# A change to a kernel

A Trainium2 kernel in raw Bass. Each change is traced through the code before it is run; then its result is given, and at the end why.

## The inputs

From the reference program:

~~~python
kernel_name = 'mk_xattn_ffn_d1_seqx_r4_c53b2c'
~~~

The reference program's inputs, by name, type and shape:

~~~text
x: float32 [4, 512, 512]
ctx_512: float32 [4, 512, 128]
L0_xattn_Wq: float32 [128, 128]
L0_xattn_Wk: float32 [128, 128]
L0_xattn_gamma_raw: float32 []
L0_ffn_w_gate: float32 [2048, 512]
L0_ffn_w_up: float32 [2048, 512]
L0_ffn_w_down: float32 [512, 2048]
~~~

## The kernel

This version passes the check below.

~~~python
from contextlib import ExitStack
import concourse.bass as bass
from concourse import mybir
P = 128
F32 = mybir.dt.float32
BF16 = mybir.dt.bfloat16
I32 = mybir.dt.int32
I8 = mybir.dt.int8
ALU = mybir.AluOpType
ACT = mybir.ActivationFunctionType
AX = mybir.AxisListType
RMAX = bass.bass_isa.ReduceOp.max
MAGIC = 12582912.0
BIG = 3.0e38
HEADS, TOP_K_RATIO = 4, 0.3
LN_EPS, RMS_EPS, Q_EPS = 1e-5, 1e-6, 1e-5
def build(nc, x, ctx_h, Wq, Wk, gamma_raw, w_gate, w_up, w_down, out):
    B, N, D = x.shape
    DM = ctx_h.shape[2]
    F = w_gate.shape[0]
    NT = N // P
    KD = D // P
    NU = F // 512
    KF = F // P
    TILES = B * NT
    GROUP = 2048
    K_TOP = max(1, int(N * TOP_K_RATIO))
    SIM_SCALE = 1.0 / (float(DM // HEADS) ** 0.5 * HEADS)
    AIM = K_TOP - 4.5
    START_Z = 0.525
    STEPS = (1 / 170, 1 / 250, 1 / 250, 1 / 500)
    LAST_STEP = 24
    LEAD = 10
    BISECTIONS = 300
    assert NT == 4 and DM == P and NU == 4 and N == D == 512
    with ExitStack() as stack:
        def sb(name, shape, dt=F32):
            return stack.enter_context(nc.sbuf_tensor(name, shape, dt))
        def ps(name, shape, dt=F32):
            return stack.enter_context(nc.psum_tensor(name, shape, dt))
        def sem(name):
            return stack.enter_context(nc.semaphore(name))
        X = sb("X", [P, B, NT, D])
        C = sb("C", [P, B, NT, DM])
        WgT = sb("WgT", [P, F // P, KD, P], BF16)
        WuT = sb("WuT", [P, F // P, KD, P], BF16)
        WdT = sb("WdT", [P, KF, D], BF16)
        identf = sb("identf", [P, P])
        onesf = sb("onesf", [P, P])
        wqk = sb("wqk", [P, 2, DM])
        M = sb("M", [P, DM])
        iota8 = sb("iota8", [P, 8])
        halfc = sb("halfc", [P, 8])
        gam = sb("gam", [P, 8])
        wsum = sb("wsum", [P, 3, 4])
        wm = sb("wm", [P, 3])
        ws = sb("ws", [P, 3])
        S0 = sb("S0", [P, 4 * GROUP])
        S1 = sb("S1", [P, 4 * GROUP])
        wq_b = sb("wq_b", [P, 2, GROUP], BF16)
        S0b = S0[:, :].bitcast(BF16)
        hq = S0b[:, 0:2 * F].rearrange("p (a f) -> p a f", a=2)
        hqT = S0b[:, 2 * F:4 * F].rearrange("p (a k m) -> p a k m", a=2, k=KF)
        junk_w = WdT[:, :, :].rearrange("p k d -> p (k d)").rearrange("p (g f) -> p g f", g=4)
        h = S1[:, 0:2 * F].rearrange("p (a f) -> p a f", a=2)
        yh = S1[:, 2 * F:3 * F]
        sg = S1[:, 3 * F:3 * F + 1024].rearrange("p (a f) -> p a f", a=2)
        junk_a = S1[:, 3 * F + 1024:4 * F].bitcast(I8).rearrange("p (a f) -> p a f", a=2)
        hT = sb("hT", [P, N])
        GT = sb("GT", [P, N])
        ROWS = [sb(f"rows{k}", [P, NT, N]) for k in range(2)]
        sig_a = sb("sig_a", [P, NT, N])
        sig_b = wq_b[:, :, :].rearrange("p a f -> p (a f)").bitcast(F32).rearrange("p (t n) -> p t n", t=NT)
        SIG = [sig_a, sig_a, sig_b, sig_a]
        mask = sb("mask", [P, N])
        below = sb("below", [P, N])
        junk_s = sb("junk_s", [P, NT, N], I8)
        qx = sb("qx", [P, NT, D], BF16)
        xqT = sb("xqT", [P, NT, KD, P], BF16)
        bnx = sb("bnx", [P, NT, 6])
        mvx = sb("mvx", [P, NT, 2])
        bns = sb("bns", [P, NT, 6])
        mvs = sb("mvs", [P, NT, 2])
        lnc = sb("lnc", [P, 4, NT])
        srch = sb("srch", [P, 8, NT])
        sd, nthr, thr_t, cs, c_fin, idx, thr, ptmp = (srch[:, k, :] for k in range(8))
        m8 = sb("m8", [P, NT, 8])
        pick = sb("pick", [P, NT, 8])
        miss = sb("miss", [P, 2])
        flag = sb("flag", [P, 2])
        brk = sb("brk", [P, 8])
        xs = sb("xs", [P, 12, NT])
        sumx, nmean, ssx, amx, var_x, rr, m_x, dx, inv_x, qsx, su_x = (xs[:, k, :] for k in range(11))
        gsc = sb("gsc", [P, 2, NT])
        usc = sb("usc", [P, 2, NT])
        su2 = sb("su2", [P, 2, NT])
        ssh = sb("ssh", [P, 4])
        am4 = sb("am4", [P, 4, NU])
        amh = sb("amh", [P, 4])
        hsc = sb("hsc", [P, 8])
        qh = sb("qh", [P, 4])
        dh = sb("dh", [P, 4])
        G = [ps(f"G{k}", [P, 512]) for k in range(2)]
        U = [ps(f"U{k}", [P, 512]) for k in range(2)]
        DN = ps("DN", [P, 512])
        AT = ps("AT", [P, 512])
        SIM = ps("SIM", [P, 512])
        TR = ps("TR", [P, 512])
        TRB = [TR, AT]
        s_small = sem("s_small")
        s_ctx = sem("s_ctx")
        s_xin = [sem(f"s_xin{k}") for k in range(B)]
        s_win = [[sem(f"s_win{w}_{g}") for g in range(4)] for w in range(3)]
        s_const = sem("s_const")
        s_wabs = sem("s_wabs")
        s_wtot = sem("s_wtot")
        s_wscale = sem("s_wscale")
        s_wy_act = sem("s_wy_act")
        s_wy_pool = sem("s_wy_pool")
        dve_step = sem("dve_step")
        s_wq = sem("s_wq")
        s_wtg = [sem(f"s_wtg{k}") for k in range(2)]
        s_m = sem("s_m")
        s_msb = sem("s_msb")
        s_gam = sem("s_gam")
        s_gamc = sem("s_gamc")
        ctxT_psum = sem("ctxT_psum")
        hT_ready = sem("hT_ready")
        gt_psum = sem("gt_psum")
        GT_ready = sem("GT_ready")
        sim_psum = sem("sim_psum")
        sim_ready = sem("sim_ready")
        sig_ready = sem("sig_ready")
        xstat = sem("xstat")
        simstat = sem("simstat")
        thr_act = sem("thr_act")
        thr_dve = sem("thr_dve")
        cnt_act = sem("cnt_act")
        miss_ready = sem("miss_ready")
        flag_ready = sem("flag_ready")
        a_ready = sem("a_ready")
        w_ready = sem("w_ready")
        aT_psum = sem("aT_psum")
        x1_ready = sem("x1_ready")
        xc_ready = sem("xc_ready")
        ssx_ready = sem("ssx_ready")
        amx_ready = sem("amx_ready")
        rr_ready = sem("rr_ready")
        qsx_ready = sem("qsx_ready")
        xcoef = sem("xcoef")
        yx_ready = sem("yx_ready")
        qx_ready = sem("qx_ready")
        xqT_ready = [sem(f"xqT_ready{k}") for k in range(NT)]
        g_psum = sem("g_psum")
        u_psum = sem("u_psum")
        silu_done = sem("silu_done")
        mul_done = sem("mul_done")
        ssh_ready = sem("ssh_ready")
        amh_ready = sem("amh_ready")
        hcoef = sem("hcoef")
        yh_ready = sem("yh_ready")
        hq_ready = sem("hq_ready")
        hqT_ready = [sem(f"hqT_ready{k}") for k in range(2)]
        down_psum = sem("down_psum")
        final_done = sem("final_done")
        s_out = sem("s_out")
        W_ORDER = [(0, 2, 1, 3), (2, 3, 0, 1), (0, 1, 2, 3)]
        STAGE = [S0, S1, S0]
        block = stack.enter_context(nc.Block())
        def attention_slot(attn, slot):
            for a in range(1, B):
                k = slot + LEAD - NU * NT * (a - 1)
                if 0 <= k <= LAST_STEP:
                    attn(a, k)
        @block.sync
        def _(sp):
            sp.dma_start(C[:, :, :, :], ctx_h.rearrange("b (t p) d -> p b t d", p=P)).then_inc(s_ctx, 16)
            sp.dma_start(wqk[:, 0, :], Wq).then_inc(s_small, 16)
            sp.dma_start(wqk[:, 1, :], Wk).then_inc(s_small, 16)
            sp.dma_start(gam[:, 0:1], gamma_raw.to_broadcast([P, 1])).then_inc(s_small, 16)
            sp.dma_start(X[:, 0], x[0].rearrange("(t p) d -> p t d", p=P)).then_inc(s_xin[0], 16)
            for w, src in ((0, w_gate), (1, w_up)):
                for g in range(4):
                    sp.dma_start(STAGE[w][:, g * GROUP:(g + 1) * GROUP].rearrange("p (c d) -> p c d", d=D),
                                 src[g * 512:(g + 1) * 512, :].rearrange("(c p) d -> p c d", p=P)
                                 ).then_inc(s_win[w][g], 16)
            for k in range(1, B):
                sp.dma_start(X[:, k], x[k].rearrange("(t p) d -> p t d", p=P)).then_inc(s_xin[k], 16)
            def w_transposes(w, dst):
                for m, g in enumerate(W_ORDER[w]):
                    n = 4 * w + m
                    sp.wait_ge(s_wq, n + 1)
                    if n >= 1:
                        sp.wait_ge(s_wtg[(n - 1) % 2], 16 * ((n - 1) // 2 + 1))
                    if w < 2:
                        o = dst[:, 4 * g:4 * g + 4].rearrange("p c k m -> p (c k) m")
                    else:
                        o = dst[:, :, g * P:(g + 1) * P]
                    sp.dma_start_transpose(o, wq_b[:, n % 2, :]).then_inc(s_wtg[n % 2], 16)
                    if w == 0:
                        sp.dma_start(S0[:, g * GROUP:(g + 1) * GROUP],
                                     w_down[g * P:(g + 1) * P, :]).then_inc(s_win[2][g], 16)
            def xq(a):
                for j in range(NT):
                    sp.wait_ge(qx_ready, NT * a + j + 1)
                    if a:
                        sp.wait_ge(u_psum, NU * (NT * (a - 1) + j + 1))
                    sp.dma_start_transpose(xqT[:, j], qx[:, j, :]).then_inc(xqT_ready[j], 16)
            def store(i):
                sp.wait_ge(final_done, i + 1)
                b, t = divmod(i, NT)
                sp.dma_start(out[b, t * P:(t + 1) * P, :], X[:, b, t, :]).then_inc(s_out, 16)
            w_transposes(0, WgT)
            w_transposes(1, WuT)
            xq(0)
            w_transposes(2, WdT)
            for i in range(TILES):
                if i % NT == NT - 2 and i + 2 < TILES:
                    xq(i // NT + 1)
                sp.wait_ge(hq_ready, i + 1)
                if i < 2:
                    sp.wait_ge(s_wq, 12)
                else:
                    sp.wait_ge(down_psum, i - 1)
                sp.dma_start_transpose(hqT[:, i % 2], hq[:, i % 2, :]).then_inc(hqT_ready[i % 2], 16)
                if i >= 2:
                    store(i - 2)
            store(TILES - 2)
            store(TILES - 1)
            sp.wait_ge(s_out, 16 * TILES)
        @block.tensor
        def _(pe):
            def pre(a):
                if a >= 2:
                    pe.wait_ge(x1_ready, NT * (a - 1))
                for j in range(NT):
                    last = nc.tensor.transpose(AT[:, j * P:(j + 1) * P], C[:, a, j, :], identf[:, :])
                last.then_inc(ctxT_psum, 1)
            def pre_g(a):
                pe.wait_ge(hT_ready, a + 1)
                nc.tensor.matmul(AT[:, :], M[:, :], hT[:, :], start=True, stop=True).then_inc(gt_psum, 1)
            def sims(a, js):
                for j in js:
                    if j == 0:
                        pe.wait_ge(GT_ready, a + 1)
                    if NT * a + j:
                        pe.wait_ge(sim_ready, NT * a + j)
                    nc.tensor.matmul(SIM[:, :], GT[:, j * P:(j + 1) * P], hT[:, :],
                                     start=True, stop=True).then_inc(sim_psum, 1)
            def a_transposes(a, js):
                pe.wait_ge(a_ready, NT * a + NT)
                for j in js:
                    if j == 1 and a + 1 < B:
                        pe.wait_ge(GT_ready, a + 2)
                    if NT * a + j >= 2:
                        pe.wait_ge(x1_ready, NT * a + j - 1)
                    for s in range(NT):
                        last = nc.tensor.transpose(TRB[j % 2][:, s * P:(s + 1) * P], SIG[a][:, s, j * P:(j + 1) * P],
                                                   identf[:, :])
                    last.then_inc(aT_psum, 1)
            def attn_mid(a, k):
                if k == 21:
                    a_transposes(a, (2, 3))
            def attn(a, k):
                if k < 4:
                    sims(a, (k,))
                elif k == 19:
                    a_transposes(a, (0, 1))
                elif k == 7 and a + 1 < B:
                    pre(a + 1)
                elif k == 9 and a + 1 < B:
                    pre_g(a + 1)
            def gate_up(i, n):
                b, t = divmod(i, NT)
                u = NU * i + n
                if n == 0:
                    pe.wait_ge(xqT_ready[t], 16 * (b + 1))
                if u >= 2:
                    pe.wait_ge(silu_done, u - 1)
                for k in range(KD):
                    last = nc.tensor.matmul(G[u % 2][:, :], xqT[:, t, k, :], WgT[:, 4 * n:4 * n + 4, k, :],
                                            start=(k == 0), stop=(k == KD - 1))
                last.then_inc(g_psum, 1)
                attention_slot(attn_mid, u)
                if u >= 2:
                    pe.wait_ge(mul_done, u - 1)
                for k in range(KD):
                    last = nc.tensor.matmul(U[u % 2][:, :], xqT[:, t, k, :], WuT[:, 4 * n:4 * n + 4, k, :],
                                            start=(k == 0), stop=(k == KD - 1))
                last.then_inc(u_psum, 1)
            def down(i):
                pe.wait_ge(hqT_ready[i % 2], 16 * (i // 2 + 1))
                if i:
                    pe.wait_ge(final_done, i)
                for k in range(KF):
                    last = nc.tensor.matmul(DN[:, :], hqT[:, i % 2, k, :], WdT[:, k, :],
                                            start=(k == 0), stop=(k == KF - 1))
                last.then_inc(down_psum, 1)
            pe.wait_ge(s_small, 48)
            pe.wait_ge(s_const, 5)
            nc.tensor.matmul(TR[:, 0:DM], wqk[:, 0, :], wqk[:, 1, :], start=True, stop=True).then_inc(s_m, 1)
            pe.wait_ge(s_ctx, 16)
            pre(0)
            pe.wait_ge(s_msb, 1)
            pre_g(0)
            sims(0, range(NT))
            def w_total(w):
                pe.wait_ge(s_wabs, 4 * (w + 1))
                if w:
                    pe.wait_ge(s_wscale, w)
                nc.tensor.matmul(DN[:, 0:4], onesf[:, :], wsum[:, w, :], start=True, stop=True).then_inc(s_wtot, 1)
            w_total(0)
            w_total(1)
            pre(1)
            pre_g(1)
            a_transposes(0, range(NT))
            sims(1, range(NT))
            w_total(2)
            pre(2)
            pre_g(2)
            pe.wait_ge(s_wtg[0], 16 * 4)
            pe.wait_ge(s_wtg[1], 16 * 4)
            for i in range(TILES):
                for n in range(NU):
                    gate_up(i, n)
                    if n == 2 and i >= 2:
                        if i == 2:
                            pe.wait_ge(s_wtg[0], 16 * 6)
                            pe.wait_ge(s_wtg[1], 16 * 6)
                        down(i - 2)
                    attention_slot(attn, NU * i + n)
            down(TILES - 2)
            down(TILES - 1)
        @block.scalar
        def _(act):
            A = nc.scalar.activation
            def evac_hT(a):
                act.wait_ge(ctxT_psum, a + 1)
                A(hT[:, :], AT[:, :], ACT.Copy).then_inc(hT_ready, 1)
            def evac_GT(a):
                act.wait_ge(gt_psum, a + 1)
                A(GT[:, :], AT[:, :], ACT.Copy).then_inc(GT_ready, 1)
            def sims(a, js):
                for j in js:
                    act.wait_ge(sim_psum, NT * a + j + 1)
                    if a >= 2:
                        act.wait_ge(qx_ready, NT * (a - 1))
                    if j == 0 and a in (1, 3):
                        act.wait_ge(aT_psum, NT * min(a, 2))
                        act.wait_ge(w_ready, NT * min(a, 2))
                    if j == 0 and a == 2:
                        act.wait_ge(s_wtg[0], 16 * 6)
                        act.wait_ge(s_wtg[1], 16 * 6)
                    A(ROWS[a % 2][:, j, :], SIM[:, :], ACT.Copy)
                    A(SIG[a][:, j, :], SIM[:, :], ACT.Tanh, scale=0.5).then_inc(sim_ready, 1)
            def counts(a, r):
                act.wait_ge(thr_act, 4 * a + r + 1)
                if a and r < 2:
                    act.wait_ge(ssx_ready, NT * a - (2 if a >= 2 and r == 0 else 0))
                for j in range(NT):
                    A(junk_s[:, j, :], ROWS[a % 2][:, j, :], ACT.Sign, bias=nthr[:, j:j + 1],
                      accum_out=cs[:, j:j + 1]).then_inc(cnt_act, 1)
            def x_squares(a, js):
                if 1 <= a < B - 1 and js[0] == 2:
                    act.wait_ge(cnt_act, NT * (4 * (a + 1) + 1))
                for j in js:
                    act.wait_ge(xc_ready, NT * a + j + 1)
                    A(junk_s[:, j, :], ROWS[a % 2][:, j, :], ACT.Square, accum_out=ssx[:, j:j + 1]).then_inc(ssx_ready, 1)
            def attn_first(a, k):
                if 1 <= k <= 4:
                    sims(a, (k - 1,))
                elif k == 8 and a + 1 < B:
                    evac_hT(a + 1)
                elif k == 10 and a + 1 < B:
                    evac_GT(a + 1)
            def attn(a, k):
                if k in (5, 7, 9, 11):
                    counts(a, (k - 5) // 2)
                elif k in (20, 22):
                    x_squares(a, (k - 20, k - 19))
            def silu(i, n):
                b, t = divmod(i, NT)
                u = NU * i + n
                act.wait_ge(g_psum, u + 1)
                if n == 0:
                    act.wait_ge(xcoef, b + 1)
                if u >= 2:
                    act.wait_ge(mul_done, u - 1)
                A(sg[:, u % 2, :], G[u % 2][:, :], ACT.Silu, scale=gsc[:, b % 2, t:t + 1]).then_inc(silu_done, 1)
            def squares(i):
                act.wait_ge(mul_done, NU * i + NU)
                if i >= 4:
                    act.wait_ge(hcoef, i - 3)
                A(junk_a[:, i % 2, :], h[:, i % 2, :], ACT.Square,
                  accum_out=ssh[:, i % 4:i % 4 + 1]).then_inc(ssh_ready, 1)
            def scale_h(i):
                act.wait_ge(hcoef, i + 1)
                if i:
                    act.wait_ge(hq_ready, i)
                A(yh, h[:, i % 2, :], ACT.Identity, bias=halfc[:, 3:4],
                  scale=qh[:, i % 4:i % 4 + 1]).then_inc(yh_ready, 1)
            def w_abs(w, groups):
                for g in groups:
                    act.wait_ge(s_win[w][g], 16)
                    A(junk_w[:, g, :], STAGE[w][:, g * GROUP:(g + 1) * GROUP], ACT.Abs,
                      accum_out=wsum[:, w, g:g + 1]).then_inc(s_wabs, 1)
            def w_scale(w, groups):
                act.wait_ge(s_wscale, w + 1)
                for g in groups:
                    seg = STAGE[w][:, g * GROUP:(g + 1) * GROUP]
                    A(seg, seg, ACT.Identity, bias=halfc[:, 3:4], scale=ws[:, w:w + 1]).then_inc(s_wy_act, 1)
            act.wait_ge(s_small, 48)
            A(gam[:, 1:2], gam[:, 0:1], ACT.Tanh, scale=0.5).then_inc(s_gam, 1)
            act.wait_ge(s_m, 1)
            A(M[:, :], TR[:, 0:DM], ACT.Copy, scale=SIM_SCALE).then_inc(s_msb, 1)
            evac_hT(0)
            evac_GT(0)
            sims(0, range(NT))
            act.wait_ge(s_const, 5)
            counts(0, 0)
            w_abs(0, (0, 1))
            counts(0, 1)
            w_scale(0, (0,))
            counts(0, 2)
            w_scale(0, (1,))
            w_abs(1, (0,))
            counts(0, 3)
            w_abs(1, (1,))
            w_scale(1, (0, 1))
            evac_hT(1)
            evac_GT(1)
            w_abs(2, (0, 1))
            sims(1, (0,))
            x_squares(0, (0, 1))
            sims(1, (1,))
            x_squares(0, (2, 3))
            sims(1, (2, 3))
            w_abs(2, (2, 3))
            counts(1, 0)
            evac_hT(2)
            counts(1, 1)
            for i in range(TILES):
                for n in range(NU):
                    attention_slot(attn_first, NU * i + n)
                    silu(i, n)
                    if i == 0 and n == 0:
                        counts(1, 2)
                    if n == 0 and i:
                        squares(i - 1)
                    if n == 2 and i:
                        scale_h(i - 1)
                    attention_slot(attn, NU * i + n)
            squares(TILES - 1)
            scale_h(TILES - 1)
        @block.vector
        def _(dve):
            V = nc.vector
            def sim_stats(a, js):
                for j in js:
                    dve.wait_ge(sim_ready, NT * a + j + 1)
                    V.bn_stats(bns[:, j, :], ROWS[a % 2][:, j, :])
                dve.drain()
                for j in js:
                    last = V.bn_aggr(mvs[:, j, :], bns[:, j, :])
                last.then_inc(simstat, 1)
            def x_stats(a, js):
                if js[0] == 0:
                    dve.wait_ge(s_xin[a], 16)
                for j in js:
                    V.bn_stats(bnx[:, j, :], X[:, a, j, :])
                dve.drain()
                for j in js:
                    last = V.bn_aggr(mvx[:, j, :], bnx[:, j, :])
                last.then_inc(xstat, 1)
            chain = [0]
            def mark(ins):
                ins.then_inc(dve_step, 1)
                chain[0] += 1
                return chain[0]
            def rank_count(a, j, t_col):
                return mark(V.tensor_scalar(mask[:, :], ROWS[a % 2][:, j, :], t_col, None, ALU.is_ge, ALU.add,
                                            accum_out=c_fin[:, j:j + 1]))
            def rank_below(a, j):
                return mark(V.scalar_tensor_tensor(below[:, :], mask[:, :], -BIG, ROWS[a % 2][:, j, :], ALU.mult, ALU.add))
            def rank_max(j):
                return mark(V.max(m8[:, j, :], below[:, :]))
            def rank(a, j, between):
                if j == 0:
                    dve.wait_ge(thr_dve, a + 1)
                n = rank_count(a, j, thr_t[:, j:j + 1])
                between()
                dve.wait_ge(dve_step, n)
                n = rank_below(a, j)
                dve.wait_ge(dve_step, n)
                rank_max(j)
            def note_misses(a):
                V.tensor_scalar(idx, c_fin, AIM, None, ALU.subtract)
                dve.drain()
                V.tensor_reduce(miss[:, 0:1], idx, AX.X, ALU.max, apply_absolute_value=True)
                dve.drain()
                V.tensor_scalar(miss[:, 1:2], miss[:, 0:1], 4.0, None, ALU.is_gt).then_inc(miss_ready, 1)
            def threshold(a):
                V.tensor_scalar(idx, c_fin, -1.0, float(K_TOP - 1), ALU.mult, ALU.add)
                dve.drain()
                V.tensor_scalar(idx, idx, 0.0, 7.0, ALU.max, ALU.min)
                dve.drain()
                for j in range(NT):
                    V.scalar_tensor_tensor(pick[:, j, :], iota8[:, :], idx[:, j:j + 1], m8[:, j, :],
                                           ALU.is_equal, ALU.mult)
                dve.drain()
                V.tensor_reduce(thr, pick[:, :, :], AX.X, ALU.add)
                dve.drain()
            def masked(a, js):
                for j in js:
                    dve.wait_ge(sig_ready, NT * a + j + 1)
                    V.scalar_tensor_tensor(SIG[a][:, j, :], ROWS[a % 2][:, j, :], thr[:, j:j + 1], SIG[a][:, j, :],
                                           ALU.is_ge, ALU.mult).then_inc(a_ready, 1)
            def x1(a, js):
                for j in js:
                    dve.wait_ge(w_ready, NT * a + j + 1)
                    dve.wait_ge(aT_psum, NT * a + j + 1)
                    V.scalar_tensor_tensor(X[:, a, j, :], TRB[j % 2][:, :], 1.0, X[:, a, j, :], ALU.mult, ALU.add,
                                           accum_out=sumx[:, j:j + 1]).then_inc(x1_ready, 1)
            def x_absmax(a, js):
                for j in js:
                    dve.wait_ge(xc_ready, NT * a + j + 1)
                    V.tensor_reduce(amx[:, j:j + 1], ROWS[a % 2][:, j, :], AX.X, ALU.max, apply_absolute_value=True)
                dve.drain()
            def x_coef(a):
                dve.wait_ge(rr_ready, a + 1)
                V.tensor_tensor(m_x, rr, amx, ALU.mult)
                dve.drain()
                V.tensor_scalar(dx, m_x, Q_EPS, 1.0 / 127.0, ALU.max, ALU.mult)
                dve.drain()
                V.reciprocal(inv_x, dx)
                dve.drain()
                V.tensor_tensor(qsx, rr, inv_x, ALU.mult).then_inc(qsx_ready, 1)
                V.tensor_scalar(gsc[:, a % 2, :], dx, wm[:, 0:1], None, ALU.mult)
                V.tensor_scalar(usc[:, a % 2, :], dx, wm[:, 1:2], None, ALU.mult)
                dve.drain()
                V.scalar_tensor_tensor(su2[:, a % 2, :], usc[:, a % 2, :], 1.0 / F, usc[:, a % 2, :],
                                       ALU.mult, ALU.mult).then_inc(xcoef, 1)
            def attn(a, k, between=None):
                if k in (3, 4):
                    sim_stats(a, (2 * k - 6, 2 * k - 5))
                elif k in (8, 9):
                    x_stats(a, (2 * k - 16, 2 * k - 15))
                elif k in (12, 13, 14, 15):
                    rank(a, k - 12, between or (lambda: None))
                    if k == 15:
                        dve.drain()
                        note_misses(a)
                elif k == 16:
                    general_path(a)
                    threshold(a)
                    masked(a, (0, 1))
                elif k == 17:
                    masked(a, (2, 3))
                elif k in (19, 21):
                    x1(a, (k - 19, k - 18))
                elif k in (20, 22):
                    x_absmax(a, (k - 20, k - 19))
                elif k == 23:
                    x_coef(a)
            def general_path(a):
                dve.wait_ge(flag_ready, a + 1)
                missed = dve.value_load(flag[0:1, 0:1].bitcast(I32))
                lo, hi, mid, c, up, dl, dr = (brk[:, k:k + 1] for k in range(7))
                with dve.If(missed != 0):
                    for j in range(NT):
                        V.tensor_reduce(lo, ROWS[a % 2][:, j, :], AX.X, ALU.min)
                        V.tensor_reduce(hi, ROWS[a % 2][:, j, :], AX.X, ALU.max)
                        V.tensor_reduce(dl, ROWS[a % 2][:, j, :], AX.X, ALU.max, apply_absolute_value=True)
                        dve.drain()
                        V.tensor_scalar(dl, dl, 1e-6, 1e-37, ALU.mult, ALU.add)
                        dve.drain()
                        V.tensor_tensor(hi, dl, hi, ALU.add)
                        dve.drain()
                        with dve.Fori(0, BISECTIONS):
                            V.tensor_scalar(dl, lo, 0.5, None, ALU.mult)
                            dve.drain()
                            V.scalar_tensor_tensor(mid, hi, 0.5, dl, ALU.mult, ALU.add)
                            dve.drain()
                            V.tensor_scalar(mask[:, :], ROWS[a % 2][:, j, :], mid, None, ALU.is_ge, ALU.add, accum_out=c)
                            dve.drain()
                            V.tensor_scalar(up, c, float(K_TOP), None, ALU.is_ge)
                            V.tensor_scalar(dr, c, float(K_TOP), None, ALU.is_lt)
                            dve.drain()
                            V.copy_predicated(lo, up.bitcast(I32), mid)
                            V.copy_predicated(hi, dr.bitcast(I32), mid)
                            dve.drain()
                        V.tensor_scalar(mask[:, :], ROWS[a % 2][:, j, :], hi, None, ALU.is_ge, ALU.add,
                                        accum_out=c_fin[:, j:j + 1])
                        dve.drain()
                        V.scalar_tensor_tensor(below[:, :], mask[:, :], -BIG, ROWS[a % 2][:, j, :], ALU.mult, ALU.add)
                        dve.drain()
                        V.max(m8[:, j, :], below[:, :])
                        dve.drain()
            def mul(i, n):
                u = NU * i + n
                dve.wait_ge(silu_done, u + 1)
                dve.wait_ge(u_psum, u + 1)
                if n == 0 and i >= 2:
                    dve.wait_ge(yh_ready, i - 1)
                V.tensor_tensor(h[:, i % 2, n * 512:(n + 1) * 512], U[u % 2][:, :], sg[:, u % 2, :],
                                ALU.mult).then_inc(mul_done, 1)
            def h_absmax(i, n):
                dve.wait_ge(mul_done, NU * i + n + 1)
                V.tensor_reduce(am4[:, i % 4, n:n + 1], h[:, i % 2, n * 512:(n + 1) * 512], AX.X, ALU.max,
                                apply_absolute_value=True)
                if n == NU - 1:
                    dve.drain()
                    V.tensor_reduce(amh[:, i % 4:i % 4 + 1], am4[:, i % 4, :], AX.X, ALU.max).then_inc(amh_ready, 1)
            def final(i):
                b, t = divmod(i, NT)
                dve.wait_ge(down_psum, i + 1)
                dve.wait_ge(hcoef, i + 1)
                V.scalar_tensor_tensor(X[:, b, t, :], DN[:, :], dh[:, i % 4:i % 4 + 1], X[:, b, t, :],
                                       ALU.mult, ALU.add).then_inc(final_done, 1)
            def w_scale(w):
                dve.wait_ge(s_wtot, w + 1)
                V.tensor_reduce(wm[:, w:w + 1], DN[:, 0:4], AX.X, ALU.add)
                dve.drain()
                V.tensor_scalar(wm[:, w:w + 1], wm[:, w:w + 1], 1.0 / (F * D), Q_EPS, ALU.mult, ALU.max)
                dve.drain()
                V.reciprocal(ws[:, w:w + 1], wm[:, w:w + 1]).then_inc(s_wscale, 1)
            w_done = [0]
            def w_abs(w, groups):
                for g in groups:
                    dve.wait_ge(s_win[w][g], 16)
                    V.tensor_reduce(wsum[:, w, g:g + 1], STAGE[w][:, g * GROUP:(g + 1) * GROUP], AX.X, ALU.add,
                                    apply_absolute_value=True).then_inc(s_wabs, 1)
            def w_quant(w, groups):
                for g in groups:
                    n = w_done[0]
                    w_done[0] += 1
                    if w < 2 and g < 2:
                        dve.wait_ge(s_wy_act, 2 * w + g + 1)
                    else:
                        dve.wait_ge(s_wy_pool, (2 * w + g - 1) if w < 2 else (4 + g + 1))
                    if n >= 2:
                        dve.wait_ge(s_wtg[n % 2], 16 * (n // 2))
                    V.tensor_scalar(wq_b[:, n % 2, :], STAGE[w][:, g * GROUP:(g + 1) * GROUP], -MAGIC, 1.0,
                                    ALU.add, ALU.min)
                    dve.drain()
                    V.tensor_scalar(wq_b[:, n % 2, :], wq_b[:, n % 2, :], -1.0, None, ALU.max).then_inc(s_wq, 1)
            attn(0, 3)
            attn(0, 4)
            attn(0, 8)
            attn(0, 9)
            w_abs(0, (2, 3))
            w_scale(0)
            w_quant(0, (0, 2, 1, 3))
            w_abs(1, (2, 3))
            for k in (12, 13, 14):
                attn(0, k)
            w_scale(1)
            attn(0, 15)
            w_quant(1, (2,))
            attn(0, 16)
            attn(0, 17)
            w_quant(1, (3, 0))
            attn(0, 19)
            attn(0, 21)
            w_quant(1, (1,))
            attn(0, 20)
            attn(0, 22)
            attn(1, 3)
            attn(0, 23)
            attn(1, 4)
            w_scale(2)
            attn(1, 8)
            attn(1, 9)
            for i in range(TILES):
                for n in range(NU):
                    u = NU * i + n
                    mul(i, n)
                    before = (lambda: h_absmax((u - 1) // NU, (u - 1) % NU)) if u else (lambda: None)
                    ranked = any(12 <= u + LEAD - NU * NT * (a - 1) < 16 for a in range(1, B))
                    if not ranked:
                        before()
                    if n == 3 and i >= 2:
                        final(i - 2)
                    attention_slot(lambda a, k: attn(a, k, before), u)
                    if u < 4:
                        w_quant(2, (u,))
            h_absmax(TILES - 1, NU - 1)
            final(TILES - 2)
            final(TILES - 1)
        @block.gpsimd
        def _(pool):
            G_ = nc.gpsimd
            rsq, root, recip = halfc[:, 0:1], halfc[:, 1:2], halfc[:, 2:3]
            def bc(col, n):
                return col.to_broadcast([P, n])
            G_.memset(identf[:, :], 0.0)
            G_.memset(onesf[:, :], 1.0).then_inc(s_const, 1)
            for k, v in enumerate((-0.5, 0.5, -1.0, MAGIC)):
                G_.memset(halfc[:, k:k + 1], v)
            for k in range(8):
                G_.memset(iota8[:, k:k + 1], float(k))
            pool.drain()
            G_.affine_select(out=identf[:, :], in_=identf[:, :], compare_op=ALU.not_equal, fill=1.0,
                             base=0, pattern=[[-1, P]], channel_multiplier=1).then_inc(s_const, 4)
            pool.wait_ge(s_gam, 1)
            G_.tensor_scalar(gam[:, 2:3], gam[:, 1:2], 0.125, 0.125, ALU.mult, ALU.add)
            G_.tensor_scalar(gam[:, 3:4], gam[:, 1:2], -0.5, 0.5, ALU.mult, ALU.add)
            pool.drain()
            def sigmoids(a, js):
                for j in js:
                    pool.wait_ge(sim_ready, NT * a + j + 1)
                    G_.tensor_scalar(SIG[a][:, j, :], SIG[a][:, j, :], gam[:, 2:3], gam[:, 2:3],
                                     ALU.mult, ALU.add).then_inc(sig_ready, 1)
            def first_threshold(a):
                pool.wait_ge(simstat, 2 * a + 2)
                G_.tensor_tensor(sd, mvs[:, :, 1], bc(root, NT), ALU.pow)
                pool.drain()
                G_.tensor_scalar(ptmp, sd, -START_Z, 0.0, ALU.mult, ALU.add)
                pool.drain()
                G_.tensor_tensor(nthr, ptmp, mvs[:, :, 0], ALU.subtract).then_inc(thr_act, 1)
            def update(a, r):
                pool.wait_ge(cnt_act, NT * (4 * a + r) + NT)
                g = STEPS[r] / 2
                G_.tensor_scalar(ptmp, cs, N - 2 * AIM, g, ALU.add, ALU.mult)
                pool.drain()
                G_.tensor_tensor(ptmp, ptmp, sd, ALU.mult)
                pool.drain()
                last = G_.tensor_tensor(nthr, nthr, ptmp, ALU.subtract)
                if r < 3:
                    last.then_inc(thr_act, 1)
                else:
                    pool.drain()
                    G_.tensor_scalar(thr_t, nthr, -1.0, 0.0, ALU.mult, ALU.add).then_inc(thr_dve, 1)
            def ln_coef(a):
                pool.wait_ge(xstat, 2 * a + 2)
                G_.tensor_scalar(lnc[:, 3, :], mvx[:, :, 1], LN_EPS, 1.0, ALU.add, ALU.mult)
                pool.drain()
                G_.tensor_tensor(lnc[:, 0, :], lnc[:, 3, :], bc(rsq, NT), ALU.pow)
                pool.drain()
                G_.tensor_scalar(lnc[:, 3, :], lnc[:, 0, :], gam[:, 3:4], 0.0, ALU.mult, ALU.add)
                pool.drain()
                G_.tensor_scalar(lnc[:, 1, :], lnc[:, 3, :], 1.0, 1.0, ALU.mult, ALU.add)
                G_.tensor_tensor(lnc[:, 2, :], lnc[:, 3, :], mvx[:, :, 0], ALU.mult)
                pool.drain()
                G_.tensor_scalar(lnc[:, 2, :], lnc[:, 2, :], -1.0, 0.0, ALU.mult, ALU.add)
                pool.drain()
            def lnx(a, js):
                for j in js:
                    G_.tensor_scalar(X[:, a, j, :], X[:, a, j, :], lnc[:, 1, j:j + 1], lnc[:, 2, j:j + 1],
                                     ALU.mult, ALU.add)
            def add_a(a, js):
                pool.drain()
                for j in js:
                    pool.wait_ge(a_ready, NT * a + j + 1)
                    G_.tensor_tensor(X[:, a, j, :], X[:, a, j, :], SIG[a][:, j, :], ALU.add).then_inc(w_ready, 1)
            def centre(a, js):
                for j in js:
                    pool.wait_ge(x1_ready, NT * a + j + 1)
                    G_.tensor_scalar(nmean[:, j:j + 1], sumx[:, j:j + 1], -1.0 / D, 0.0, ALU.mult, ALU.add)
                    pool.drain()
                    G_.tensor_scalar(ROWS[a % 2][:, j, :], X[:, a, j, :], nmean[:, j:j + 1], 1.0,
                                     ALU.add, ALU.mult).then_inc(xc_ready, 1)
            def x_rr(a):
                pool.wait_ge(ssx_ready, NT * a + NT)
                G_.tensor_scalar(var_x, ssx, (1.0 + RMS_EPS) / D, LN_EPS * RMS_EPS, ALU.mult, ALU.add)
                pool.drain()
                G_.tensor_tensor(rr, var_x, bc(rsq, NT), ALU.pow).then_inc(rr_ready, 1)
            def x_round(a, js):
                pool.wait_ge(qsx_ready, a + 1)
                for j in js:
                    G_.tensor_scalar(ROWS[a % 2][:, j, :], ROWS[a % 2][:, j, :], qsx[:, j:j + 1], MAGIC, ALU.mult, ALU.add)
                    pool.drain()
                    if a:
                        pool.wait_ge(xqT_ready[j], 16 * a)
                    G_.tensor_scalar(qx[:, j, :], ROWS[a % 2][:, j, :], -MAGIC, 1.0, ALU.add, ALU.mult).then_inc(qx_ready, 1)
            def any_miss(a):
                pool.wait_ge(miss_ready, a + 1)
                G_.partition_all_reduce(flag[:, 0:1], miss[:, 1:2], P, RMAX).then_inc(flag_ready, 1)
            def attn(a, k):
                if k == 4:
                    first_threshold(a)
                elif k in (5, 7, 9, 11):
                    update(a, (k - 5) // 2)
                elif k == 8:
                    sigmoids(a, (0, 1))
                elif k == 13:
                    sigmoids(a, (2, 3))
                elif k == 10:
                    ln_coef(a)
                elif k in (12, 14):
                    lnx(a, (k - 12, k - 11))
                elif k == 15:
                    any_miss(a)
                elif k in (16, 17):
                    add_a(a, (2 * k - 32, 2 * k - 31))
                elif k in (19, 21):
                    centre(a, (k - 19, k - 18))
                elif k == 22:
                    x_rr(a)
                elif k in (23, 24):
                    x_round(a, (2 * k - 46, 2 * k - 45))
            def h_coef(i):
                b, t = divmod(i, NT)
                c = i % 4
                su, su2f = usc[:, b % 2, t:t + 1], su2[:, b % 2, t:t + 1]
                v, r, sr, m, inv = (hsc[:, n:n + 1] for n in range(5))
                if t == 0:
                    pool.wait_ge(xcoef, b + 1)
                pool.wait_ge(ssh_ready, i + 1)
                G_.tensor_scalar(v, ssh[:, c:c + 1], su2f, RMS_EPS, ALU.mult, ALU.add)
                pool.drain()
                G_.tensor_tensor(r, v, rsq, ALU.pow)
                pool.drain()
                G_.tensor_tensor(sr, r, su, ALU.mult)
                pool.drain()
                pool.wait_ge(amh_ready, i + 1)
                G_.tensor_scalar(m, amh[:, c:c + 1], sr, Q_EPS, ALU.mult, ALU.max)
                pool.drain()
                G_.tensor_tensor(inv, m, recip, ALU.pow)
                if i >= 4:
                    pool.wait_ge(final_done, i - 3)
                G_.tensor_scalar(dh[:, c:c + 1], m, 1.0 / 127.0, wm[:, 2:3], ALU.mult, ALU.mult)
                pool.drain()
                G_.tensor_scalar(qh[:, c:c + 1], inv, sr, 127.0, ALU.mult, ALU.mult).then_inc(hcoef, 1)
            def h_round(i):
                pool.wait_ge(yh_ready, i + 1)
                if i >= 2:
                    pool.wait_ge(hqT_ready[i % 2], 16 * (i // 2))
                G_.tensor_scalar(hq[:, i % 2, :], yh, -MAGIC, 1.0, ALU.add, ALU.mult).then_inc(hq_ready, 1)
            def w_scale(w, groups):
                pool.wait_ge(s_wscale, w + 1)
                for g in groups:
                    seg = STAGE[w][:, g * GROUP:(g + 1) * GROUP]
                    G_.tensor_scalar(seg, seg, ws[:, w:w + 1], MAGIC, ALU.mult, ALU.add).then_inc(s_wy_pool, 1)
            attn(0, 4)
            attn(0, 8)
            attn(0, 5)
            w_scale(0, (2,))
            attn(0, 7)
            w_scale(0, (3,))
            attn(0, 9)
            attn(0, 13)
            attn(0, 10)
            attn(0, 12)
            attn(0, 11)
            attn(0, 14)
            w_scale(1, (2,))
            attn(0, 15)
            w_scale(1, (3,))
            for k in (16, 17, 19, 21, 22, 23, 24):
                attn(0, k)
            for k in (4, 5, 7):
                attn(1, k)
            w_scale(2, (0, 1))
            attn(1, 8)
            attn(1, 9)
            for i in range(TILES):
                for n in range(NU):
                    if n == 1 and i:
                        h_coef(i - 1)
                    if n == 3 and i:
                        if i == 1:
                            pool.wait_ge(s_wq, 9)
                        h_round(i - 1)
                    attention_slot(attn, NU * i + n)
                    if i == 0 and n < 2:
                        w_scale(2, (2 + n,))
            h_coef(TILES - 1)
            h_round(TILES - 1)
_INS = ["x", "ctx_512", "L0_xattn_Wq", "L0_xattn_Wk", "L0_xattn_gamma_raw", "L0_ffn_w_gate", "L0_ffn_w_up",
        "L0_ffn_w_down"]
def kernel(**inputs):
    import numpy as _np
    import concourse.bacc as _bacc
    from concourse import mybir as _mybir
    from concourse.bass_utils import run_bass_kernel_spmd as _run
    nc = _bacc.Bacc("TRN2", target_bir_lowering=False, num_devices=1)
    arrays, args = {}, []
    for name in _INS:
        a = _np.ascontiguousarray(inputs[name])
        if a.ndim == 0:
            a = a.reshape(1, 1)
        arrays[f"in_{name}"] = a
        args.append(nc.dram_tensor(f"in_{name}", a.shape, _mybir.dt.from_np(a.dtype), kind="ExternalInput").ap())
    shape = arrays["in_x"].shape
    args.append(nc.dram_tensor("out_0", shape, _mybir.dt.float32, kind="ExternalOutput").ap())
    build(nc, *args)
    r = _run(nc, [arrays], core_ids=[0])
    return r.results[0]["out_0"]
~~~

## The check

Each version is built for the chip and then run in the instruction-level simulator with its race detector on. The run must end, and the outputs must be finite and agree with the reference within bounds. A version can fail by a data race, a semaphore race, a deadlock, NaN or inf, wrong values, a read of memory that it has not written, or a refusal by the build. The simulator fills memory that was never written with NaN and refuses most reads of bytes that still belong to an earlier tile.

## Change 1, to the kernel above

~~~diff
--- before.py
+++ after.py
@@ -6,6 +6,7 @@
 BF16 = mybir.dt.bfloat16
 I32 = mybir.dt.int32
 I8 = mybir.dt.int8
+I16 = mybir.dt.int16
 ALU = mybir.AluOpType
 ACT = mybir.ActivationFunctionType
 AX = mybir.AxisListType
@@ -115,8 +116,6 @@
         s_wabs = sem("s_wabs")
         s_wtot = sem("s_wtot")
         s_wscale = sem("s_wscale")
-        s_wy_act = sem("s_wy_act")
-        s_wy_pool = sem("s_wy_pool")
         dve_step = sem("dve_step")
         s_wq = sem("s_wq")
         s_wtg = [sem(f"s_wtg{k}") for k in range(2)]
@@ -404,11 +403,6 @@
                     act.wait_ge(s_win[w][g], 16)
                     A(junk_w[:, g, :], STAGE[w][:, g * GROUP:(g + 1) * GROUP], ACT.Abs,
                       accum_out=wsum[:, w, g:g + 1]).then_inc(s_wabs, 1)
-            def w_scale(w, groups):
-                act.wait_ge(s_wscale, w + 1)
-                for g in groups:
-                    seg = STAGE[w][:, g * GROUP:(g + 1) * GROUP]
-                    A(seg, seg, ACT.Identity, bias=halfc[:, 3:4], scale=ws[:, w:w + 1]).then_inc(s_wy_act, 1)
             act.wait_ge(s_small, 48)
             A(gam[:, 1:2], gam[:, 0:1], ACT.Tanh, scale=0.5).then_inc(s_gam, 1)
             act.wait_ge(s_m, 1)
@@ -420,13 +414,10 @@
             counts(0, 0)
             w_abs(0, (0, 1))
             counts(0, 1)
-            w_scale(0, (0,))
             counts(0, 2)
-            w_scale(0, (1,))
             w_abs(1, (0,))
             counts(0, 3)
             w_abs(1, (1,))
-            w_scale(1, (0, 1))
             evac_hT(1)
             evac_GT(1)
             w_abs(2, (0, 1))
@@ -634,16 +625,13 @@
                 for g in groups:
                     n = w_done[0]
                     w_done[0] += 1
-                    if w < 2 and g < 2:
-                        dve.wait_ge(s_wy_act, 2 * w + g + 1)
-                    else:
-                        dve.wait_ge(s_wy_pool, (2 * w + g - 1) if w < 2 else (4 + g + 1))
                     if n >= 2:
                         dve.wait_ge(s_wtg[n % 2], 16 * (n // 2))
-                    V.tensor_scalar(wq_b[:, n % 2, :], STAGE[w][:, g * GROUP:(g + 1) * GROUP], -MAGIC, 1.0,
-                                    ALU.add, ALU.min)
+                    q = wq_b[:, n % 2, :]
+                    V.tensor_scalar(q.bitcast(I16), STAGE[w][:, g * GROUP:(g + 1) * GROUP], ws[:, w:w + 1], 1.0,
+                                    ALU.mult, ALU.min)
                     dve.drain()
-                    V.tensor_scalar(wq_b[:, n % 2, :], wq_b[:, n % 2, :], -1.0, None, ALU.max).then_inc(s_wq, 1)
+                    V.tensor_scalar(q, q.bitcast(I16), -1.0, None, ALU.max).then_inc(s_wq, 1)
             attn(0, 3)
             attn(0, 4)
             attn(0, 8)
@@ -827,31 +815,21 @@
                 if i >= 2:
                     pool.wait_ge(hqT_ready[i % 2], 16 * (i // 2))
                 G_.tensor_scalar(hq[:, i % 2, :], yh, -MAGIC, 1.0, ALU.add, ALU.mult).then_inc(hq_ready, 1)
-            def w_scale(w, groups):
-                pool.wait_ge(s_wscale, w + 1)
-                for g in groups:
-                    seg = STAGE[w][:, g * GROUP:(g + 1) * GROUP]
-                    G_.tensor_scalar(seg, seg, ws[:, w:w + 1], MAGIC, ALU.mult, ALU.add).then_inc(s_wy_pool, 1)
             attn(0, 4)
             attn(0, 8)
             attn(0, 5)
-            w_scale(0, (2,))
             attn(0, 7)
-            w_scale(0, (3,))
             attn(0, 9)
             attn(0, 13)
             attn(0, 10)
             attn(0, 12)
             attn(0, 11)
             attn(0, 14)
-            w_scale(1, (2,))
             attn(0, 15)
-            w_scale(1, (3,))
             for k in (16, 17, 19, 21, 22, 23, 24):
                 attn(0, k)
             for k in (4, 5, 7):
                 attn(1, k)
-            w_scale(2, (0, 1))
             attn(1, 8)
             attn(1, 9)
             for i in range(TILES):
@@ -863,8 +841,6 @@
                             pool.wait_ge(s_wq, 9)
                         h_round(i - 1)
                     attention_slot(attn, NU * i + n)
-                    if i == 0 and n < 2:
-                        w_scale(2, (2 + n,))
             h_coef(TILES - 1)
             h_round(TILES - 1)
 _INS = ["x", "ctx_512", "L0_xattn_Wq", "L0_xattn_Wk", "L0_xattn_gamma_raw", "L0_ffn_w_gate", "L0_ffn_w_up",
~~~

### Trace

1. The diff, hunk by hunk.
 - A name `I16` is added.
 - Semaphores `s_wy_act` and `s_wy_pool` are dropped.
 - ACT's `w_scale` helper is removed. It waited on `s_wscale` and rewrote `STAGE[w]` groups in place.
 - ACT's three calls to that helper go: weight 0 groups 0 and 1, and weight 1 groups 0 and 1.
 - DVE's `w_quant` loses its wait on `s_wy_act`/`s_wy_pool`. Its first `tensor_scalar` now reads raw `STAGE[w]` and the pointer scalar `ws[:, w:w + 1]`, and writes `wq_b[:, n % 2, :]` viewed as int16. Its second reads that int16 view and writes bf16 over the same bytes.
 - Pool's `w_scale` helper and its six call lines go, with their `s_wscale` waits.

2. Arithmetic first. The old path computed w*ws + MAGIC in fp32, then subtracted MAGIC and clipped to [-1, 1]. The new path computes min(w*ws, 1.0), converts to int16 on write, then applies max with -1. The question is whether the result stays ternary. Clipping above at 1.0 before rounding gives the same as clipping after, because 1.0 is an integer. Below, a weight is at most some tens of mean magnitudes, so int16 holds it. The remaining matter is whether the float-to-int16 write rounds to nearest or truncates. The Trainium skill does not say, so this stays a small residue.

3. Operand legality. `q` is a [P, 2048] bf16 slice, and its int16 view has the same element size and shape. The scalar `ws` is [P, 1] fp32, and the skill's Vector engine page allows a pointer scalar at its own dtype. All operands lie in SBUF and start at partition 0. In the second instruction each element is read and written at the same address at equal width, and `dve.drain()` stands between the two instructions. Nothing here would be refused.

4. Who writes `ws` before its new reader? DVE's `w_scale` ends with `V.reciprocal(ws[:, w:w + 1], wm[:, w:w + 1]).then_inc(s_wscale, 1)`. No drain follows it. Before the change the readers were ACT and Pool, each behind `wait_ge(s_wscale, w + 1)`, and DVE then waited for their `s_wy_*` increments. Now DVE reads `ws` itself and waits on none of these.

5. Weight 0 by hand. The DVE stream has `w_scale(0)` followed directly by `w_quant(0, (0, 2, 1, 3))`. On the first trip n = 0, so `if n >= 2:` is false and no `s_wtg` wait is issued. The next DVE instruction after the reciprocal is therefore `V.tensor_scalar(q.bitcast(I16), STAGE[0][:, 0:2048], ws[:, 0:1], ...)`. No wait, drain or other DVE instruction lies between them.
 Does the queue itself order the two? The skill's Vector engine page says the DRAIN after each op does not make a same-engine read-after-write safe, and gives a [P,1] result used as the next op's per-partition scalar as a measured stale read. That is this pattern, with a reciprocal as the producer. The kernel elsewhere drains between every dependent DVE pair, including the two pairs inside `w_scale`. The read of `ws[:, 0:1]` is unordered with its write.

6. Remaining trips of weight 0. For n = 1 (group 2), the drain inside trip 0 follows the reciprocal, so the write of `ws` is complete. Trips n = 2 and 3 come later still. Only the first read is exposed.

7. Weight 1. After `w_scale(1)` comes `attn(0, 15)`, whose `rank` waits on `dve_step` and which then runs `dve.drain()` before `note_misses`. `w_quant(1, (2,))` is behind that drain, so this read is ordered.

8. Weight 2. `w_scale(2)` is followed by `attn(1, 8)` and `attn(1, 9)`. Each runs `x_stats`, which holds a `dve.drain()`. `w_quant(2, (0,))` comes after the first `mul`, so `ws[:, 2:3]` is settled.

9. Does DVE still know that STAGE data has landed? For groups 0 and 1 of weights 0 and 1, and for all groups of weight 2, DVE itself waits on no `s_win`. The chain is ACT's `w_abs` wait on `s_win[w][g]`, then `s_wabs`, then PE's `pe.wait_ge(s_wabs, 4 * (w + 1))`, then `s_wtot`, then `dve.wait_ge(s_wtot, w + 1)` in `w_scale`. ACT and DVE both feed `s_wabs`, and every total of 4 is complete before that weight's matmul. DVE has groups 2 and 3 from its own waits. This holds through the total semaphore.

10. Overwriting S0 by `w_down`. SP issues that DMA for group g after `sp.wait_ge(s_wq, n + 1)`, which the second quantising op raises after the drain following the STAGE read. ACT's absolute-value reads precede `s_wtot`. Ordered.

11. The aliases on S1. `sg` occupies group 3 and is written by ACT in `silu(0, 0)` behind `g_psum`. PE raises that only after `s_wtg` reaches 64 on both semaphores, which covers eight transposes and so `s_wq` 8. `h` covers groups 0 and 1 and is written by DVE's `mul`, which waits on `u_psum`, from the same chain. `yh` in group 2 follows `hcoef`. The removed scaling passes leave no uncovered reader here.

12. The aliases on S0. `hq` covers the floats of group 0, and Pool waits `s_wq` 9 before the first `h_round`. `hqT` covers group 1, and SP waits `s_wq` 12 for i < 2. Quantisation of weight 2 groups 0 and 1 is trips 9 and 10 of that count, so both hold.

13. Waits lost with the Pool blocks. Pool's wait for `s_wscale` 3 also covered its read of `wm[:, 2:3]` in `h_coef`. Now `h_coef(0)` waits on `ssh_ready` and `amh_ready`. The latter is raised by DVE after `mul(0, 3)`, past the drains that follow `w_scale(2)`. ACT's `halfc` read in `scale_h` is behind `hcoef`, which Pool raises long after writing `halfc`. Both close.

14. Could anything block? Only waits and their producers were deleted, and no remaining line waits on either dropped semaphore. `s_wscale` still serves PE's `w_total(1)` and `w_total(2)`, and DVE still raises it three times. No cycle arises.

15. Weighing. The exposed access is DVE's first read of `ws[:, 0:1]`, immediately after the reciprocal that writes it. It is present on every schedule because the two instructions are adjacent in one stream with nothing between. If the stale bytes were never written, NaN could follow, but the race detector should report the unordered pair at that point, before any output. Conversion rounding is a lesser residue. The expected outcome is a data race.

Verdict before the run: it fails with a data race (chance of passing: 7 in 100).

### Result

The version failed with a data race.

~~~text
RaceCondition: Single-core race (core 0)
READ(ws) without proper synchronization with prior op WRITE(ws) which is DVE instruction #21, but this READ is only synchronized with DVE instructions through #20.
Prior Instruction I-1893 : DVE Reciprocal out=[dt.float32@ws_set:[[3, 128], [1, 1]]] in=[dt.float32@wm_set:[[3, 128], [1, 1]]]  update:S[s_wscale]++1
Current Instruction I-1894 : DVE TensorScalarPtr out=[dt.int16@wq_b_set:[[4096, 128], [1, 2048]]] in=[dt.float32@S0_set:[[8192, 128], [1, 2048]], dt.float32@ws_set:[[3, 128], [1, 1]], 1] op0=AluOpType.mult reverse0=False op1=AluOpType.min reverse1=False apply_transpose=False is_tensor_scalar_addr=False is_scalar_tensor_tensor=False is_tensor_tensor_scan=False negate_second_output=False 
~~~

## Trying a fix

Step 5 found it: DVE #21 (I-1893, reciprocal) writes `ws`; I-1894 reads it, ordered only through #20. A wait or an explicit drain must separate them. Separately, deleting ACT's `s_wscale` waits lets weight-1 `s_wabs` increments satisfy PE's wait for 4 early; `w_abs` needs that order back.

~~~diff
--- before.py
+++ after.py
@@ -401,4 +401,6 @@
             def w_abs(w, groups):
                 for g in groups:
+                    if w:
+                        act.wait_ge(s_wscale, w)
                     act.wait_ge(s_win[w][g], 16)
                     A(junk_w[:, g, :], STAGE[w][:, g * GROUP:(g + 1) * GROUP], ACT.Abs,
@@ -616,4 +618,5 @@
                 dve.drain()
                 V.reciprocal(ws[:, w:w + 1], wm[:, w:w + 1]).then_inc(s_wscale, 1)
+                dve.drain()
             w_done = [0]
             def w_abs(w, groups):
~~~

The drain completes every `ws` write before DVE's next read. ACT now adds weight w's `s_wabs` counts only after `s_wscale` reaches w, hence after PE's wait for the previous total. The removed `w_scale` calls already waited for 1 and 2 before these places, so no cycle is likely. The main remaining risk is the int16 write: truncation instead of rounding to nearest would give wrong ternary weights. Another ordering lost with the scaling passes is a smaller risk. Chance of passing: 80 in 100.

The patched version passed the check.

The pass confirms that the order on `ws` now holds and that the simulator's int16 conversion keeps the outputs within the check's bounds; nothing was run on a chip. Neither hunk was run alone, so the pass does not prove that the `s_wabs` repair was needed. The patch cures the race and keeps the change. It adds some spare order: the drain is needed only after `w_scale(0)`, and for weight 1 a wait on `s_wtot` would do. For weight 2 ACT needs no added wait, because `evac_hT(1)` already waits for PE's `pre(1)`, which follows `w_total(1)`. ACT's weight-1 sums may no longer overlap weight 0's scale computation.

## Why change 1 failed

The rule that decides the case is the Trainium skill's: on the Vector engine, program order and the per-op DRAIN do not make a same-engine read-after-write safe. The skill measured stale reads with a `[P,1]` `tensor_reduce` result used as the next op's scalar, so with a reciprocal as the producer a chip would likely be harmed too. Before the change only ACT and Pool read `ws`, each behind `wait_ge(s_wscale, w + 1)`.

The trace in hindsight. Step 5 decided it. Its aside that the kernel elsewhere drains between every dependent DVE pair is false: `rank` orders its pairs by waits on `dve_step`, and `h_absmax` waits on `mul_done` for `h`. Step 9 is false at "every total of 4 is complete before that weight's matmul". With ACT's `w_scale(0, ...)` gone, ACT can add two counts from `w_abs(0, (0, 1))` and two from weight 1, reaching 4 with no DVE increment. Those two weight-1 increments were ordered neither after PE's wait nor after the DVE increments that it was meant to count, so `w_total(0)` could read `wsum[:, 0, 2:4]` early. No run reported this second fault; the patched version orders the counts again by `act.wait_ge(s_wscale, w)`. Step 9's narrower point, that groups 0 and 1 have landed, survives. The int16 rounding doubt of step 2 is settled for the simulator only, since the patched version keeps that conversion and passes.

To carry over. When a consumer is moved onto the engine that produces one of its operands, check for a wait or drain between the two instructions. When a block is removed, recheck any semaphore shared by two engines that its wait kept in step.
